# A change to a kernel

A Trainium2 kernel in raw Bass. Each change is traced through the code before it is run; then its result is given, and at the end why.

## The inputs

The reference program's inputs, by name, type and shape:

~~~text
x: float32 [8, 256, 128]
ctx_1024: float32 [8, 64, 128]
mask_SxS2_if1: int32 [256, 64]
mask_BxS2_bk0: bool [8, 64]
L0_xattn_w_sim: float32 [384]
L0_xattn_b_sim: float32 [1]
L0_xattn_W_qv: float32 [512, 128]
L0_xattn_b_qv: float32 [128]
L0_ffn_gate_w: float32 [128, 8]
L0_ffn_gate_b: float32 [8]
L0_ffn_w1: float32 [8, 128, 512]
L0_ffn_b1: float32 [8, 512]
L0_ffn_w2: float32 [8, 512, 128]
L0_ffn_b2: float32 [8, 128]
L1_xattn_Wq: float32 [128, 128]
L1_xattn_bq: float32 [128]
L1_xattn_Wk: float32 [128, 128]
L1_xattn_bk: float32 [128]
L1_xattn_Wv: float32 [128, 128]
L1_xattn_bv: float32 [128]
L1_xattn_Wo: float32 [128, 128]
L1_xattn_bo: float32 [128]
L1_ffn_bn_gamma: float32 [128]
L1_ffn_bn_beta: float32 [128]
L1_ffn_w_q: float32 [2048, 128]
L1_ffn_keys_p: float32 [8, 32, 2, 128]
L1_ffn_down: float32 [8192, 128]
L1_ffn_up: float32 [8192, 128]
L2_xattn_q_w: float32 [128, 128]
L2_xattn_q_b: float32 [128]
L2_xattn_kv_w: float32 [128, 256]
L2_xattn_kv_b: float32 [256]
L2_xattn_proj_w: float32 [128, 128]
L2_xattn_proj_b: float32 [128]
L2_ffn_router_w0: float32 [128, 32]
L2_ffn_wg0: float32 [32, 128, 64]
L2_ffn_wu0: float32 [32, 128, 64]
L2_ffn_wd0: float32 [32, 64, 128]
L2_ffn_router_w1: float32 [128, 32]
L2_ffn_wg1: float32 [32, 128, 64]
L2_ffn_wu1: float32 [32, 128, 64]
L2_ffn_wd1: float32 [32, 64, 128]
L3_xattn_Wq: float32 [128, 1024]
L3_xattn_bq: float32 [1024]
L3_xattn_Wk: float32 [128, 1024]
L3_xattn_bk: float32 [1024]
L3_xattn_Wv: float32 [128, 1024]
L3_xattn_bv: float32 [1024]
L3_xattn_Wo: float32 [1024, 128]
L3_xattn_bo: float32 [128]
L3_xattn_ln_gamma: float32 [128]
L3_xattn_ln_beta: float32 [128]
L3_ffn_gate_w: float32 [64, 128]
L3_ffn_gate_bias: float32 [64]
L3_ffn_We_gate: float32 [64, 128, 64]
L3_ffn_We_up: float32 [64, 128, 64]
L3_ffn_We_down: float32 [64, 64, 128]
L3_ffn_Ws_gate: float32 [128, 64]
L3_ffn_Ws_up: float32 [128, 64]
L3_ffn_Ws_down: float32 [64, 128]
~~~

## The kernel

This version passes the check below. Parts that the changes do not touch are left out, as marked.

~~~python
from contextlib import ExitStack
import concourse.bass as bass
from concourse import mybir
F32 = mybir.dt.float32
F32R = mybir.dt.float32r
BF16 = mybir.dt.bfloat16
I32 = mybir.dt.int32
U32 = mybir.dt.uint32
U8 = mybir.dt.uint8
ALU = mybir.AluOpType
ACT = mybir.ActivationFunctionType
AX = mybir.AxisListType
P = 128
D = 128
B, S, C = 8, 256, 64
T = B * S
NT = T // P
BLK = 512
NB = T // BLK
TPB = BLK // P
H = 16
HC = H * C
# ... lines 23 to 26 left out
E2, E3, FH = 32, 64, 64
# ... lines 28 to 31 left out
class Tally:
    def __init__(self, eng, sem):
        self.eng, self.sem, self.n = eng, sem, 0
    def mark(self, ins):
        ins.then_inc(self.sem, 1)
        self.n = self.n + 1
        return ins
    def wait(self):
        self.eng.wait_ge(self.sem, self.n)
    def settle(self, ins):
        self.mark(ins)
        self.wait()
    def enter(self, i, per):
        self.base, self.per = self.n, per
        self.n = self.base + i * per
    def leave(self, times):
# ... lines 48 to 59 stand in the diff
    with eng.Fori(1, NB - 1) as i:
        for r in range(TPB):
            step(i * TPB + r, r, i)
    for n in range(NT - TPB, NT):
        step(n, n % TPB, NB - 1)
COLS = {}
ROWS = {}
def _place(table, names):
    at = 0
# ... lines 69 to 76 left out
class Core:
    def __init__(self, nc, ctx, dram):
        self.nc, self.ctx, self.dram = nc, ctx, dram
        self.own_sems, self.last_sems = [], []
        self.offset = {}
        def sb(name, shape, dt=F32):
            self.offset[name] = nc.sbuf_base
            return ctx.enter_context(nc.sbuf_tensor(name, shape, dt))
        self.X = sb("X", [P, NT, D])
        self.XN = sb("XN", [P, NT, D])
        self.XT = sb("XT", [P, T])
        self.RA = sb("RA", [P, 12288])
        self.RB = sb("RB", [P, 16384])
        self.RC = sb("RC", [P, 8448])
        self.RW = sb("RW", [P, 4096])
        self.identf = sb("identf", [P, P])
# ... lines 93 to 99 stand in the diff
        self.before = sb("before", [P, G3 * G3])
        self.gates = sb("gates", [P, 2 * E2 + E3])
        self.eps = sb("eps", [P, 1])
        self.cols = sb("cols", [P, NCOLS])
        self.rows = sb("rows", [P, NROWS])
        self.ctxT = sb("ctxT", [P, B * C])
        self.stats = sb("stats", [P, NT, 6])
        self.mom = sb("mom", [P, 8, NT])
        self.region = {"RA": self.RA, "RB": self.RB, "RC": self.RC, "RD": self.RD}
        self.PS = ctx.enter_context(nc.psum_tensor("PS", [P, 8, BLK], F32))
        self.PB = self.PS[:].bitcast(BF16)
    def rounded(self, name, region, at, width, partitions=P):
        return self.nc.alloc_sbuf_tensor_at(name, [partitions, width], F32R, offset=self.offset[region] + 4 * at)[:]
    def sem(self, name):
        self.own_sems.append(self.nc.alloc_semaphore(name=name))
        return self.own_sems[-1]
    def lasting_sem(self, name):
        return self.ctx.enter_context(self.nc.semaphore(name))
    def clear_last(self, pool):
        if self.last_sems:
            self.nc.clear_and_free_semaphores(self.last_sems)
        self.last_sems, self.own_sems = self.own_sems, []
    def col(self, name, k=0):
        at, _ = COLS[name]
        return self.cols[:, at + k:at + k + 1]
    def row(self, name):
        at, width = ROWS[name]
        return self.rows[:, at:at + width]
def over(ap, axis, n):
    ap = ap.unsqueeze(axis)
    shape = list(ap.shape)
    shape[axis] = n
    return ap.broadcast_to(shape)
class Norm:
    def __init__(self, k, name, src, turn=True, counted=False):
        self.k, self.src, self.turn = k, src, turn
        self.counted = counted
        self.var_ready = k.sem(f"{name}_var_ready")
        self.std_ready = k.sem(f"{name}_std_ready")
        self.xn_ready = k.sem(f"{name}_xn_ready")
        self.xt_turned = k.sem(f"{name}_xt_turned")
        self.xt_ready = k.sem(f"{name}_xt_ready")
def count_tile(dve, k, src, t, added, n, paced):
    dve.wait_ge(added, n)
    if paced is not None and not isinstance(n, int):
        dve.sem_inc(paced, 1)
    return dve.bn_stats(k.stats[:, t, :], src[:, t, :])
def norm_vector(dve, k, nm, own, loaded=None, between=None):
    st, mom = k.stats, k.mom
# ... lines 149 to 168 left out
def norm_scalar(act, k, nm, first=None, high=None):
# ... lines 170 to 181 left out
    def __init__(self, k, name, src, region, at, counted=False):
        super().__init__(k, name, src, counted=counted)
        self.XH, self.XL = k.rounded(f"{name}_x_high", region, at, T), k.rounded(f"{name}_x_rest", "XN", 0, T)
        self.xh_ready, self.xl_ready = k.sem(f"{name}_xh_ready"), k.sem(f"{name}_xl_ready")
# ... lines 186 to 193 left out
def norm_tensor(pe, k, nm, behind=None):
    for t in range(NT):
        pe.wait_ge(nm.xn_ready, t + 1)
        mm = pe.transpose(k.PS[:, t // TPB, bass.ts(t % TPB, P)], k.XN[:, t, :], k.identf[:])
# ... lines 198 to 204 left out
    nc, dram = k.nc, k.dram
    k.made, k.zeroed = k.lasting_sem("constants_made"), k.lasting_sem("zeroed")
# ... lines 207 to 210 left out
    k.att_loaded, k.keys_loaded = k.lasting_sem("att_loaded"), k.lasting_sem("keys_loaded")
    k.l2f_loaded, k.l3x_loaded = k.lasting_sem("l2f_loaded"), k.lasting_sem("l3x_loaded")
    k.l3f_loaded, k.l3d_loaded = k.lasting_sem("l3f_loaded"), k.lasting_sem("l3d_loaded")
# ... lines 214 to 228 left out
        def _(sp):
            xv = dram["x"].rearrange("(t p) d -> p t d", p=P)
            for q in range(NB):
                sp.dma_start(k.X[:, 4 * q:4 * q + 4, :], xv[:, 4 * q:4 * q + 4, :]).then_inc(k.x_loaded[q], 16)
        @block.gpsimd
        def _(pool):
            own = Tally(pool, k.made)
            own.settle(pool.memset(k.identf[:], 0.0))
            own.settle(pool.affine_select(out=k.identf[:], in_=k.identf[:], compare_op=ALU.not_equal, fill=1.0,
                                          base=0, pattern=[[-1, P]], channel_multiplier=1))
def loads(sp, k):
    dram = k.dram
# ... lines 241 to 245 left out
    sp.dma_start(k.ctxK, dram["ctxK"]).then_inc(k.l0x_loaded, 16)
    sp.dma_start(k.Wqv, dram["Wqv"]).then_inc(k.l0x_loaded, 16)
    sp.dma_start(k.W1_0, dram["w1_0"]).then_inc(k.w1_loaded, 16)
    sp.dma_start(k.W2_0, dram["w2_0"]).then_inc(k.l0f_loaded, 16)
    sp.dma_start(k.b2_0, dram["b2_0"]).then_inc(k.l0f_loaded, 16)
    sp.dma_start(k.gw0, dram["gw0"]).then_inc(k.l0f_loaded, 16)
    for n in range(2):
        sp.dma_start(k.Wa[n], dram[f"wa{n + 1}"]).then_inc(k.att_loaded, 16)
    sp.dma_start(k.mask1, dram["mask1"]).then_inc(k.att_loaded, 16)
    sp.dma_start(k.RC[:, 7936:8064].bitcast(I32),
                 dram["mask2"].broadcast_to([P, B * C // 4])).then_inc(k.att_loaded, 16)
    sp.dma_start(k.RC[:, 0:2048], dram["w_q"]).then_inc(k.keys_loaded, 16)
    sp.dma_start(k.RC[:, 2048:2560], dram["keysT"]).then_inc(k.keys_loaded, 16)
    sp.dma_start(k.RC[:, 2560:3584], dram["downT"]).then_inc(k.keys_loaded, 16)
    sp.dma_start(k.RC[:, 3584:4608], dram["up"]).then_inc(k.keys_loaded, 16)
# ... lines 261 to 267 stand in the diff
    dve.tensor_scalar(k.mask1_add, k.mask1, 0, FAR, ALU.is_equal, ALU.mult).then_inc(k.masks_made, 1)
    dve.tensor_scalar(k.mask2_add, k.mask2, 0, FAR, ALU.not_equal, ALU.mult).then_inc(k.masks_made, 1)
def constants(pool, k, own):
    own.settle(pool.iota(k.iota[:], pattern=[[1, E2]], base=0, channel_multiplier=0,
                         allow_small_or_imprecise_dtypes=True))
# ... lines 273 to 279 stand in the diff
                                  base=P // H - 1, pattern=[[P // H, H]], channel_multiplier=-1))
    own.settle(pool.tensor_tensor(k.head8[:], k.head16[:, 0:H // 2], k.head16[:, H // 2:], ALU.add))
# ... lines 282 to 289 stand in the diff
class Pieces:
    def __init__(self, k, name, region, at, pieces, rows=P):
        self.pieces = []
        for n, (width, rest_region, rest_at) in enumerate(pieces):
            self.pieces.append((k.region[region][0:rows, at:at + width],
                                k.rounded(f"{name}_high{n}", region, at, width, rows),
# ... lines 296 to 302 left out
    def pair(self, at, width=P):
        return self.cut(at, width)[1:]
class Split:
    def __init__(self, k, name):
        self.rounded, self.subtracted = k.sem(f"{name}_rounded"), k.sem(f"{name}_subtracted")
        self.ready, self.paced = k.sem(f"{name}_parts_split"), k.sem(f"{name}_paced")
    def round(self, act, span):
        whole, high, rest = span
        act.activation(rest, whole, ACT.Copy).then_inc(self.rounded, 1)
    def subtract(self, pool, n, span):
        whole, high, rest = span
        pool.wait_ge(self.rounded, n + 1)
        pool.sem_inc(self.paced, 1)
        pool.tensor_tensor(rest, whole, rest, ALU.subtract).then_inc(self.subtracted, 1)
    def finish(self, act, n, span):
        whole, high, rest = span
        act.wait_ge(self.subtracted, n + 1)
        act.sem_inc(self.paced, 1)
        act.activation(high, whole, ACT.Copy).then_inc(self.ready, 1)
def keep_busy(pe, k, bank, times):
    for _ in range(times):
        pe.matmul(k.PS[:, bank, 0:P], k.identf[:], k.identf[:], start=True, stop=True)
def similarity_attention(k):
    nc, PS, RB = k.nc, k.PS, k.RB
    nm = Norm(k, "l0x", k.X)
# ... lines 328 to 334 left out
    vec, gps = k.sem("l0x_vector"), k.sem("l0x_gpsimd")
    w_ready, sim_ready = k.sem("l0x_w_ready"), k.sem("l0x_sim_ready")
    max_ready, shifted, exped = k.sem("l0x_max_ready"), k.sem("l0x_shifted"), k.sem("l0x_exped")
# ... lines 338 to 342 left out
    out_done, biased, x_added = k.sem("l0x_out_done"), k.sem("l0x_biased"), k.sem("l0x_x_added")
# ... lines 344 to 360 left out
    SIM, MT, BC, HC = 4, 6, 6, 7
# ... lines 362 to 365 left out
        def _(sp):
            loads(sp, k)
# ... lines 368 to 516 left out
    def __init__(self, gate, up, down, bias=0.0, spread=None, fresh=True):
        self.gate, self.up, self.down, self.bias = gate, up, down, bias
        self.spread, self.fresh = spread, fresh
        self.rows = gate[0].shape[1]
# ... lines 521 to 526 left out
    def __init__(self, k, name, pieces, width, loaded, count):
        super().__init__(k, name)
        self.pieces, self.width, self.loaded, self.count = pieces, width, loaded, count
    def span(self, i, r):
        return tuple(a[:, bass.ts(i, self.width)] for a in self.pieces[r])
class Later(Split):
    def __init__(self, k, name, first, jobs, needs):
        super().__init__(k, name)
        self.first, self.jobs, self.needs = first, jobs, needs
    def need(self, pe, what, c):
        if (what, c) in self.needs:
            pe.wait_ge(self.ready, self.needs[what, c])
class Experts:
    GATE, UP, ACC, TURN = 0, 2, 6, 7
    def __init__(self, k, name, passes, func, nm, ring, later=None):
        self.k, self.passes, self.func = k, passes, func
        self.nm, self.XH, self.XL, self.later = nm, nm.XH, nm.XL, later
        region, at = ring
# ... lines 545 to 556 left out
        self.out_added = k.sem(f"{name}_out_added")
        self.paced, self.paced_count = k.sem(f"{name}_paced"), k.sem(f"{name}_paced_count")
# ... lines 559 to 607 left out
    k, K, PS = e.k, e.K, e.k.PS
    def down(j, c, st):
        pe.wait_ge(e.hidden_ready, j * K + c + 1)
        rows = slice(0, st.rows)
        product3(pe, PS[:, e.ACC, :], st.down, (e.HIGH[c][rows, :], e.REST[c][rows, :]),
                 start=(c == 0 and extra is None), stop=(c == K - 1)).then_inc(e.down_done, 1)
    def turn():
        for r in range(TPB):
            mm = pe.transpose(PS[:, e.TURN, bass.ts(r, P)], e.OT[:, bass.ts(r, P)], k.identf[:])
        mm.then_inc(e.out_turned, 1)
    def block(j, i, g, steps, before):
        first = isinstance(j, int) and j == 0
# ... lines 620 to 660 left out
    PS, K = e.k.PS, e.K
# ... lines 662 to 690 left out
def experts_vector(dve, e, count=True):
    k, PS, K = e.k, e.k.PS, e.K
# ... lines 693 to 731 left out
def experts_sync(sp, e, r, between=None):
# ... lines 733 to 736 left out
    for at, (g, i, c, n) in enumerate(e.spread_steps()):
# ... lines 738 to 742 left out
        first, count = e.passes[g][c].spread
        rows = over(r.kept[first:first + count, bass.ts(i, BLK)], 0, P // count)
# ... lines 745 to 758 left out
class Route:
    LOGITS, TURN = 4, 4
    def __init__(self, k, name, experts, groups):
        self.k, self.E, self.G, self.R = k, experts, groups, NT * groups
        n = NT * groups * experts
        RB = k.RB
        self.rows = lambda at: RB[:, at:at + n].rearrange("p (r e) -> p r e", e=experts)
        self.L, self.W, self.T1, self.T2 = (self.rows(at) for at in (0, 1024, 2048, 3072))
        self.top = RB[:, 5632:5632 + 8 * self.R].rearrange("p (r j) -> p r j", j=8)
        self.at = RB[:, 5888:5888 + 8 * self.R].bitcast(U32).rearrange("p (r j) -> p r j", j=8)
# ... lines 769 to 771 left out
        self.kept = k.nc.dram_tensor(f"{name}_kept", (groups * experts, T), F32, kind="Internal").ap()
        self.kept_ready = [k.sem(f"{name}_kept_ready{q}") for q in range(NB)]
        self.logits_ready = k.sem(f"{name}_logits_ready")
        self.shifted = k.sem(f"{name}_route_shifted")
        self.exped = k.sem(f"{name}_route_exped")
# ... lines 777 to 784 left out
        mm = pe.matmul(r.logits[:, bass.ts(t, w)], k.XT[:, bass.ts(t, P)], gate, start=True, stop=True)
# ... lines 786 to 822 left out
        mm = pe.transpose(k.PS[0:r.G * r.E, r.TURN + t // TPB, bass.ts(t % TPB, P)], w, k.identf[:])
# ... lines 824 to 829 left out
def gelu_experts(k):
    nm, r = SplitNorm(k, "l0f", k.X, "RB", 8320, counted=True), Route(k, "l0f", E0, 1)
# ... lines 832 to 836 left out
    vec = k.sem("l0f_vector")
    def bias2(pe, i):
        pe.matmul(k.PS[:, ex.ACC, :], k.b2_0, r.WT[:, bass.ts(i, BLK)], start=True, stop=False)
    with k.nc.Block() as block:
        @block.sync
        def _(sp):
            experts_sync(sp, ex, r)
        @block.gpsimd
        def _(pool):
            k.clear_last(pool)
            experts_gpsimd(pool, ex)
        @block.vector
        def _(dve):
            own = Tally(dve, vec)
            nm.vector(dve, own)
            route_top2(dve, k, r, own, k.row("gate_b"), renormalise=True)
            experts_vector(dve, ex)
        @block.scalar
        def _(act):
            norm_scalar(act, k, nm, high=nm.high)
            route_exp(act, r)
            act.preload_act_table(ex.func)
            experts_scalar(act, ex, r)
        @block.tensor
        def _(pe):
# ... lines 862 to 1164 stand in the diff
    s = lambda what: k.sem(f"l{n}x_{what}")
    vec, gps, bv_loaded = s("vector"), s("gpsimd"), s("bv_loaded")
    v_ready, v_biased, v_placed, k_ready, k_placed = s("v_ready"), s("v_biased"), s("v_placed"), s("k_ready"), s("k_placed")
    bk_masked, q_ready, q_stored, biased = s("bk_masked"), s("q_ready"), s("q_stored"), s("biased")
    score_ready, shifted, exped, p_turned, p_stored = s("score_ready"), s("shifted"), s("exped"), s("p_turned"), s("p_stored")
    pv_ready, scaled, out_ready, out_added = s("pv_ready"), s("scaled"), s("out_ready"), s("out_added")
    wq, wk, wv, wo = (wa[:, m, :] for m in range(4))
# ... lines 1172 to 1174 left out
    QT = RB[:, 6144:8192]
    SS = [RB[:, 8192 + HC * r:8192 + HC * (r + 1)] for r in range(4)]
    PT = [RB[:, 12288 + HC * r:12288 + HC * (r + 1)] for r in range(2)]
    rec = [RB[:, 14336 + P * r:14336 + P * (r + 1)] for r in range(2)]
    oT = [RB[:, 14592 + P * r:14592 + P * (r + 1)] for r in range(2)]
    Vb = RB[:, 14848:15872].rearrange("p (b t e) -> p b t e", b=B, t=4)
    bv = k.RW[:, 0:D]
    top = [k.RW[:, 128 + H * r:128 + H * (r + 1)] for r in range(2)]
    masked_bk = k.RW[:, 160:160 + H // 2]
    TURN, PV, OUT, KB = 4, 6, 7, 7
    score = [PS[:, 2 * r:2 * r + 2, :].rearrange("p a f -> p (a f)") for r in range(2)]
    turn_ps = PS[:, TURN:TURN + 2, :].rearrange("p a f -> p (a f)")
    v_ps = turn_ps.rearrange("p (b t e) -> p b t e", b=B, t=4)
    heads = lambda a: a.rearrange("p (h c) -> p h c", c=C)
    scale = (D // H) ** -0.5
    with nc.Block() as block:
        @block.sync
        def _(sp):
            sp.dma_start(bv, k.dram[f"bv{n}"].broadcast_to([P, D])).then_inc(bv_loaded, 16)
            if before:
                before(sp)
# ... lines 1196 to 1254 left out
            def store_q(q):
                act.wait_ge(q_ready, q + 1)
                act.activation(QT[:, bass.ts(q, BLK)], PS[:, PV + q % 2, :], ACT.Identity,
                               bias=k.col(f"bq{n}")).then_inc(q_stored, 1)
# ... lines 1259 to 1263 left out
            def exp(t):
                act.wait_ge(shifted, t + 1)
                act.activation(SS[t % 4], SS[t % 4], ACT.Exp, scale=scale).then_inc(exped, 1)
# ... lines 1267 to 1375 left out
def product_keys(k):
    nc, PS, RA, RB, RC = k.nc, k.PS, k.RA, k.RB, k.RC
    nm = Norm(k, "l1f", k.X, counted=True)
    s = lambda what: k.sem(f"l1f_{what}")
    vec, paced = s("vector"), s("paced")
# ... lines 1381 to 1385 left out
    m_ready, out_ready, out_added = s("m_ready"), s("out_ready"), s("out_added")
# ... lines 1387 to 1400 left out
    mv, bstd, brstd, scale, shift, tmp = (k.mom[:, j, 0:2] for j in range(6))
    OUT, SP, Z, WF = 6, 7, 6, 7
# ... lines 1403 to 1441 left out
            def add_out(n):
                dve.wait_ge(out_ready, n + 1)
                dve.tensor_tensor(k.X[:, n, :], k.X[:, n, :], PS[:, OUT, 0:D], ALU.add).then_inc(out_added, 1)
# ... lines 1445 to 1591 left out
    ahead = Ahead(k, "l2f_first", [k.l2f_first.cut(at, n // 4) for at in range(0, n, n // 4)], n // 16,
                  k.l2f_loaded, 96)
    narrow_attention(k, 2, k.Wa[1], k.mask2_add, False, before=load, ahead=ahead)
def silu_experts(k):
    nm, r = SplitNorm(k, "l2f", k.X, "RB", 8320, counted=True), Route(k, "l2f", E2, 2)
# ... lines 1597 to 1612 left out
    vec = k.sem("l2f_vector")
    with k.nc.Block() as block:
# ... lines 1615 to 1624 left out
        def _(pool):
            k.clear_last(pool)
            experts_gpsimd(pool, ex)
# ... lines 1628 to 1634 left out
        def _(act):
# ... lines 1636 to 1640 left out
        def _(pe):
            norm_tensor(pe, k, nm, behind=lambda b: route_logits(pe, k, r, nm, k.gates[:, 0:2 * E2], b))
            experts_tensor(pe, ex, r)
class PostNorm:
    def __init__(self, k):
        self.k, self.nm, self.shifted = k, Norm(k, "l3y", k.XN, turn=False, counted=True), k.sem("l3y_shifted")
    def vector(self, dve, own, out_added):
        k = self.k
        dve.wait_ge(out_added, NT)
        norm_vector(dve, k, self.nm, own)
        dve.wait_ge(self.nm.xn_ready, NT)
        own.settle(dve.tensor_tensor(k.XN[:], k.XN[:], over(k.row("ln_gamma"), 1, NT), ALU.mult))
        dve.wait_ge(self.shifted, 1)
        dve.tensor_tensor(k.X[:], k.X[:], k.XN[:], ALU.add)
    def scalar(self, act):
        norm_scalar(act, self.k, self.nm)
    def gpsimd(self, pool):
# ... lines 1658 to 1685 stand in the diff
    groups = lambda a: full(a).rearrange("p (g e) -> p g e", e=GE)
    four = lambda a: full(a).rearrange("p (t g h) -> p t g h", g=G3, h=G3)
    small = k.RB[:, 8320:8320 + 8 * NT * G3].rearrange("p (n g) -> p n g", n=8)
    total, rank, low = (small[:, n, :] for n in range(3))
    pg = lambda a: a.rearrange("p (t g) -> p t g", g=G3)
    dve.wait_ge(r.exped, 1)
# ... lines 1692 to 1731 left out
    nm, r = SplitNorm(k, "l3f", k.X, "RA", 5376), Route(k, "l3f", E2, 2)
# ... lines 1733 to 1737 left out
    pair = lambda at: k.l3f_first.pair(at) if at < 7168 else tail.pair(at - 7168)
# ... lines 1739 to 1751 left out
    vec = k.sem("l3f_vector")
# ... lines 1753 to 1767 left out
        def _(pool):
            k.clear_last(pool)
            later.subtract(pool, 0, later.first[0])
            experts_gpsimd(pool, ex)
# ... lines 1772 to 1788 left out
        def _(pe):
            norm_tensor(pe, k, nm, behind=lambda b: route_logits(pe, k, r, nm, k.gates[:, 2 * E2:2 * E2 + E3], b))
            experts_tensor(pe, ex, r)
# ... lines 1792 to 1841 left out
    col = lambda z: z.reshape(-1, P).T
# ... lines 1843 to 1858 left out
    dram = {}
    for name, a in arrays.items():
        dram[name] = nc.dram_tensor(f"in_{name}", a.shape, _mybir.dt.from_np(a.dtype), kind="ExternalInput").ap()
# ... lines 1862 to 1865 left out
~~~

## The check

Each version is built for the chip and then run in the instruction-level simulator with its race detector on. The run must end, and the outputs must be finite and agree with the reference within bounds. A version can fail by a data race, a semaphore race, a deadlock, NaN or inf, wrong values, a read of memory that it has not written, or a refusal by the build. The simulator fills memory that was never written with NaN and refuses most reads of bytes that still belong to an earlier tile. The race detector takes semaphore waits and drains, with what follows from them, as order. Queue order serves between TensorE's matmuls and transposes, except in the row-tile case below; on another engine it does not order a compute instruction's write after an earlier compute instruction's read, whatever the distance. It also counts as data races, when nothing orders them, two engines on one PSUM bank and 32-partition quadrant, reads included; two matmuls from different row tiles of one tiling mode into one bank and quadrant; and two Pool instructions in which different Q7 cores both read or both write the same 16 partitions, the cores being counted from each operand's start partition. A wait on an engine's compute instruction covers its earlier compute instructions. Most reads of SBUF or PSUM bytes last written under another tensor's name are refused, padding included.

## Change 1, to the kernel above

~~~diff
--- before.py
+++ after.py
@@ -48,12 +48,6 @@
         self.n = self.base + times * self.per
 def known(n, least):
     return not isinstance(n, int) or n >= least
-def rolled(eng, total, unroll, step):
-    for n in range(unroll):
-        step(n, n)
-    with eng.Fori(1, total // unroll) as i:
-        for r in range(unroll):
-            step(i * unroll + r, r)
 def run_tiles(eng, step):
     for n in range(TPB):
         step(n, n, 0)
@@ -93,7 +87,6 @@
         self.identb = sb("identb", [P, P], BF16)
         self.RD = sb("RD", [P, 3584])
         self.head16 = sb("head16", [P, H])
-        self.head2 = sb("head2", [P, 2])
         self.head8 = sb("head8", [P, H // 2])
         self.vmask = sb("vmask", [P, 2, 32])
         self.iota = sb("iota", [P, E2])
@@ -261,7 +254,6 @@
 def fills(dve, k):
     dve.memset(k.eps[:], EPS).then_inc(k.zeroed, 1)
     dve.memset(k.head16[:], 1.0).then_inc(k.zeroed, 1)
-    dve.memset(k.head2[:], 0.0).then_inc(k.zeroed, 1)
     dve.memset(k.vmask[:], 0.0).then_inc(k.zeroed, 1)
 def additive_masks(dve, k):
     dve.wait_ge(k.att_loaded, 64)
@@ -273,7 +265,7 @@
     own.settle(pool.memset(k.identb[:], 0.0))
     own.settle(pool.affine_select(out=k.identb[:], in_=k.identb[:], compare_op=ALU.not_equal, fill=1.0, base=0,
                                   pattern=[[-1, P]], channel_multiplier=1))
-    pool.wait_ge(k.zeroed, 4)
+    pool.wait_ge(k.zeroed, 3)
     own.settle(pool.affine_select(out=k.head16[:], in_=k.head16[:], compare_op=ALU.is_ge, fill=0.0, base=0,
                                   pattern=[[-(P // H), H]], channel_multiplier=1))
     own.settle(pool.affine_select(out=k.head16[:], in_=k.head16[:], compare_op=ALU.is_ge, fill=0.0,
@@ -282,8 +274,6 @@
     for s in range(2):
         for u in range(2):
             own.settle(pool.memset(k.vmask[64 * s:64 * s + 64, u, 8 * (2 * u + s):8 * (2 * u + s) + 8], 1.0))
-    own.settle(pool.memset(k.head2[0:64, 0:1], 1.0))
-    own.settle(pool.memset(k.head2[64:P, 1:2], 1.0))
     own.settle(pool.memset(k.before[:], 1.0))
     own.settle(pool.affine_select(out=k.before[:], in_=k.before[:], compare_op=ALU.is_gt, fill=0.0, base=0,
                                   pattern=[[1, G3], [-1, G3]], channel_multiplier=0))
@@ -862,303 +852,6 @@
             pe.wait_ge(k.l0f_loaded, 48)
             norm_tensor(pe, k, nm, behind=lambda b: route_logits(pe, k, r, nm, k.gw0, b))
             experts_tensor(pe, ex, r, extra=bias2)
-class Heads:
-    def __init__(self, name, chunks, wq, wk, wv, wo, bq, bk, bv, scale, head_mask, QT, VT,
-                 spare, bk_all, counted, mask=None, per_tile=False, ahead=None):
-        self.counted, self.ahead = counted, ahead
-        self.name, self.chunks, self.spare, self.bk_all = name, chunks, spare, bk_all
-        self.wq, self.wk, self.wv, self.wo = wq, wk, wv, wo
-        self.bq, self.bk, self.bv, self.scale = bq, bk, bv, scale
-        self.head_mask, self.QT, self.VT = head_mask, QT, VT
-        self.mask, self.per_tile = mask, per_tile
-def heads_attention(k, hd, bias_row, weights_loaded, before=None, after=None, late=None):
-    nc, PS = k.nc, k.PS
-    nm = Norm(k, hd.name, k.X, counted=hd.counted)
-    target = k.XN if after else k.X
-    s = lambda what: k.sem(f"{hd.name}_{what}")
-    vec = s("vector")
-    k_ready, v_ready, v_biased, bk_masked = s("k_ready"), s("v_ready"), s("v_biased"), s("bk_masked")
-    k_masked, paced = (s("k_masked_vector"), s("k_masked_scalar")), s("paced")
-    v_spread, vw_ready, vw_stored = s("v_spread"), s("vw_ready"), s("vw_stored")
-    q_ready, q_stored, score_ready, shifted = s("q_ready"), s("q_stored"), s("score_ready"), s("shifted")
-    exped, summed, normed, p_turned, p_stored = s("exped"), s("summed"), s("normed"), s("p_turned"), s("p_stored")
-    out_ready, out_added, biased = s("out_ready"), s("out_added"), s("biased")
-    NC, HPC = hd.chunks, H // hd.chunks
-    Kall = k.RB[:, 0:8192].rearrange("p (b h c) -> p b h c", b=B, h=H)
-    Kflat = k.RB[:, 0:8192].rearrange("p (b n) -> p b n", b=B)
-    VW = k.RB[:, 8192:16384].rearrange("p (b c n) -> p b c n", b=B, n=D)
-    VWflat = k.RB[:, 8192:16384].rearrange("p (b n) -> p b n", b=B)
-    SS = hd.spare + [k.RW[:, bass.ts(r, HC)] for r in range(2)]
-    PT = k.RW[:, 2 * HC:3 * HC]
-    VM = SS[2:4]
-    small = k.RW[:, 3 * HC:]
-    top, tot, rec = ([small[:, at + H * r:at + H * (r + 1)] for r in range(4)] for at in (512, 576, 640))
-    PTB, OUT, Q = 4, 6, 7
-    score = [PS[:, 2 * r:2 * r + 2, :].rearrange("p a f -> p (a f)") for r in range(2)]
-    vw_ps = [PS[:, 4 + 2 * r:6 + 2 * r, :].rearrange("p a f -> p (a f)") for r in range(2)]
-    turn_ps = PS[:, PTB:PTB + 2, :].rearrange("p a f -> p (a f)")
-    masked_bk = small[:, 704:704 + H]
-    key_jobs = [(c, range(HPC)) for c in range(NC)] if NC > 1 else [(0, range(0, H // 2)), (0, range(H // 2, H))]
-    key_bank = lambda n: PS[:, n % 2, :].rearrange("p (b c) -> p b c", b=B)
-    JOBS = max(1, NC // 2)
-    CPJ = NC // JOBS
-    def query_bank(b, j, ahead):
-        return Q if not ahead else 2 + j % 2 if b == 0 else Q - j % 2
-    with nc.Block() as block:
-        if before is not None:
-            @block.sync
-            def _(sp):
-                before(sp)
-                if late:
-                    late(sp, out_added)
-        @block.vector
-        def _(dve):
-            own = Tally(dve, vec)
-            dve.tensor_tensor(masked_bk.rearrange("p (n h) -> p n h", n=NC), over(hd.bk_all, 2, HPC),
-                              over(hd.head_mask, 1, NC), ALU.mult).then_inc(bk_masked, 1)
-            norm_vector(dve, k, nm, own)
-            if after:
-                dve.wait_ge(nm.xt_turned, NB)
-            dve.wait_ge(nm.xn_ready, NT)
-            dve.tensor_tensor(target[:], target[:], over(k.row(bias_row), 1, NT), ALU.add).then_inc(biased, 1)
-            for n, (c, heads) in enumerate(key_jobs):
-                if n % 2 == 0:
-                    dve.wait_ge(k_ready, n + 1)
-                    for h in heads:
-                        ins = dve.tensor_scalar(Kall[:, :, c * HPC + h, :], key_bank(n), hd.bk(c),
-                                                hd.head_mask[:, h:h + 1], ALU.add, ALU.mult)
-                    ins.then_inc(k_masked[0], 1)
-            def add_out(n):
-                dve.wait_ge(out_ready, n + 1)
-                x = target[:, n, :]
-                dve.tensor_tensor(x, x, PS[:, OUT, 0:D], ALU.add).then_inc(out_added, 1)
-            def total(n, r):
-                dve.wait_ge(exped, n + 1)
-                own.settle(dve.tensor_reduce(tot[r], SS[r].rearrange("p (h c) -> p h c", c=C), AX.X, ALU.add))
-                dve.reciprocal(rec[r], tot[r]).then_inc(summed, 1)
-            def step(n, r):
-                dve.wait_ge(score_ready, n + 1)
-                if isinstance(n, int) and n == 2:
-                    dve.wait_ge(vw_ready, B)
-                if known(n, 4):
-                    dve.wait_ge(p_turned, n - 3)
-                sv = score[r % 2].rearrange("p (h c) -> p h c", c=C)
-                own.settle(dve.tensor_reduce(top[r], sv, AX.X, ALU.max))
-                dve.tensor_tensor(SS[r].rearrange("p (h c) -> p h c", c=C), sv, over(top[r], 2, C),
-                                  ALU.subtract).then_inc(shifted, 1)
-                if known(n, 1):
-                    total(n - 1, (r - 1) % 4)
-                if isinstance(n, int) and n == 3:
-                    dve.wait_ge(biased, 1)
-                if known(n, 3):
-                    add_out(n - 3)
-                if known(n, 4):
-                    count_tile(dve, k, target, n - 4, out_added, n - 3, paced)
-            for n in range(4):
-                step(n, n)
-            with dve.Fori(1, NT // 4) as i:
-                own.enter(i - 1, 8)
-                for r in range(4):
-                    step(i * 4 + r, r)
-            own.leave(NT // 4 - 1)
-            total(NT - 1, 3)
-            for n in range(NT - 3, NT):
-                add_out(n)
-                count_tile(dve, k, target, n - 1, out_added, n, paced)
-            own.settle(count_tile(dve, k, target, NT - 1, out_added, NT, paced))
-            if after:
-                after.vector(dve, own, out_added)
-        @block.scalar
-        def _(act):
-            def store_values():
-                act.preload_act_table(ACT.Exp)
-                for c in range(NC):
-                    act.wait_ge(v_ready, c + 1)
-                    act.activation(hd.VT[:, c, :], PS[:, 6 + c % 2, :], ACT.Identity,
-                                   bias=hd.bv(c)).then_inc(v_biased, 1)
-            def store_vw(b):
-                act.wait_ge(vw_ready, b + 1)
-                act.activation(VWflat[:, b, :], vw_ps[b % 2], ACT.Copy).then_inc(vw_stored, 1)
-            norm_scalar(act, k, nm, first=store_values)
-            act.wait_ge(bk_masked, 1)
-            for n, (c, heads) in enumerate(key_jobs):
-                if n % 2:
-                    act.wait_ge(k_ready, n + 1)
-                    for h in heads:
-                        at = c * HPC + h
-                        ins = act.activation(Kall[:, :, at, :], key_bank(n), ACT.Identity,
-                                             bias=masked_bk[:, at:at + 1], scale=hd.head_mask[:, h:h + 1])
-                    ins.then_inc(k_masked[1], 1)
-            def store_q(b, slot, j, ahead=False):
-                act.wait_ge(q_ready, b * JOBS + j + 1)
-                bank = query_bank(b, j, ahead)
-                for c in range(CPJ):
-                    ins = act.activation(hd.QT[slot][:, j * CPJ + c, :], PS[:, bank, bass.ts(c, S)], ACT.Identity,
-                                         bias=hd.bq(j * CPJ + c))
-                ins.then_inc(q_stored, 1)
-            def exp(n, r):
-                act.wait_ge(shifted, n + 1)
-                act.activation(SS[r], SS[r], ACT.Exp, scale=hd.scale).then_inc(exped, 1)
-            def step(n, r, ahead):
-                for b, slot, j in ahead:
-                    store_q(b, slot, j)
-                act.wait_ge(p_turned, n + 1)
-                if known(n, 1):
-                    act.wait_ge(out_ready, n)
-                act.activation(PT, turn_ps, ACT.Copy).then_inc(p_stored, 1)
-                if not isinstance(n, int) or n + 2 < NT:
-                    exp(n + 2, (r + 2) % 4)
-                if hd.ahead:
-                    if not isinstance(n, int) or n + 2 < NT:
-                        hd.ahead.round(act, hd.ahead.span(step.i + (r + 2) // 4, (r + 2) % 4))
-                    hd.ahead.finish(act, n, hd.ahead.span(step.i, r))
-            for j in range(JOBS):
-                store_q(0, 0, j, ahead=True)
-            for b in range(B):
-                store_vw(b)
-                if b in (2, 4):
-                    exp(b // 2 - 1, b // 2 - 1)
-            for j in range(JOBS):
-                store_q(1, 1, j, ahead=True)
-            if hd.ahead:
-                act.wait_ge(hd.ahead.loaded, hd.ahead.count)
-                for r in range(2):
-                    hd.ahead.round(act, hd.ahead.span(0, r))
-            attention_steps(act, step, JOBS)
-            if after:
-                after.scalar(act)
-        @block.gpsimd
-        def _(pool):
-            k.clear_last(pool)
-            pool.wait_ge(v_biased, NC)
-            def spread_values(b, r):
-                if known(b, 2):
-                    pool.wait_ge(vw_ready, b - 1)
-                if NC == 1:
-                    v = over(hd.VT[:, 0, bass.ts(b, C)], 1, H)
-                    m = over(hd.head_mask, 2, C)
-                    o = VM[r].rearrange("p (h c) -> p h c", c=C)
-                else:
-                    v = over(hd.VT[:, :, bass.ts(b, C)], 2, HPC)
-                    m = over(over(hd.head_mask, 1, NC), 3, C)
-                    o = VM[r].rearrange("p (n h c) -> p n h c", h=HPC, c=C)
-                pool.tensor_tensor(o, v, m, ALU.mult).then_inc(v_spread, 1)
-            rolled(pool, B, 2, spread_values)
-            with pool.Fori(0, NT // 4) as i:
-                for r in range(4):
-                    pool.wait_ge(summed, i * 4 + r + 1)
-                    sv = SS[r].rearrange("p (h c) -> p h c", c=C)
-                    pool.tensor_tensor(sv, sv, over(rec[r], 2, C), ALU.mult).then_inc(normed, 1)
-                    if hd.ahead:
-                        hd.ahead.subtract(pool, i * 4 + r, hd.ahead.span(i, r))
-            if after:
-                after.gpsimd(pool)
-        @block.tensor
-        def _(pe):
-            for sm, n in weights_loaded:
-                pe.wait_ge(sm, n)
-            for c in range(NC):
-                if c >= 2:
-                    pe.wait_ge(v_biased, c - 1)
-                pe.matmul(PS[:, 6 + c % 2, :], hd.wv(c), k.ctxT[:], start=True, stop=True).then_inc(v_ready, 1)
-            def value_products(b):
-                pe.wait_ge(v_spread, b + 1)
-                if b >= 2:
-                    pe.wait_ge(vw_stored, b - 1)
-                for c in range(8):
-                    mm = pe.matmul(vw_ps[b % 2][:, bass.ts(c, D)], VM[b % 2][:, bass.ts(c, P)], hd.wo(c),
-                                   start=True, stop=True)
-                mm.then_inc(vw_ready, 1)
-            norm_tensor(pe, k, nm)
-            pe.wait_ge(nm.xt_ready, 2)
-            for n, (c, heads) in enumerate(key_jobs):
-                if n >= 2:
-                    pe.wait_ge(k_masked[n % 2], n // 2)
-                pe.matmul(PS[:, n % 2, :], hd.wk(c), k.ctxT[:], start=True, stop=True).then_inc(k_ready, 1)
-            pe.wait_ge(nm.xt_ready, NB)
-            def make_q(b, slot, j, ahead=False):
-                if not ahead:
-                    pe.wait_ge(q_stored, b * JOBS + j)
-                elif j >= 2:
-                    pe.wait_ge(q_stored, b * JOBS + j - 1)
-                bank = query_bank(b, j, ahead)
-                for c in range(CPJ):
-                    mm = pe.matmul(PS[:, bank, bass.ts(c, S)], hd.wq(j * CPJ + c), k.XT[:, bass.ts(b, S)],
-                                   start=True, stop=True)
-                mm.then_inc(q_ready, 1)
-            def scores(n, b, r):
-                pe.wait_ge(q_stored, (b + 1) * JOBS)
-                q = lambda c, slot=r // 2: hd.QT[slot][:, c, bass.ts(r % 2, P)]
-                to = score[r % 2]
-                if known(n, 2):
-                    pe.wait_ge(shifted, n - 1)
-                masked = hd.mask is not None
-                if NC == 1:
-                    for half in range(2):
-                        mm = pe.matmul(to[:, bass.ts(half, BLK)], q(0), Kflat[:, b, bass.ts(half, BLK)],
-                                       start=True, stop=not masked)
-                        if masked:
-                            m = hd.mask[:, r % 2, :] if hd.per_tile else hd.mask[:, b, :]
-                            mm = pe.matmul(to[:, bass.ts(half, BLK)].rearrange("p (h c) -> p h c", c=C),
-                                           k.identb[:], over(m, 1, H // 2), start=False, stop=True)
-                else:
-                    for c in range(NC):
-                        mm = pe.matmul(to[:, bass.ts(c, P)], q(c), Kflat[:, b, bass.ts(c, P)], start=True, stop=True)
-                mm.then_inc(score_ready, 1)
-            def turn(n, r):
-                pe.wait_ge(normed, n + 1)
-                if known(n, 1):
-                    pe.wait_ge(p_stored, n)
-                for c in range(8):
-                    mm = pe.transpose(turn_ps[:, bass.ts(c, P)], SS[r][:, bass.ts(c, P)], k.identf[:])
-                mm.then_inc(p_turned, 1)
-            def output(n, b):
-                pe.wait_ge(p_stored, n + 1)
-                if known(n, 1):
-                    pe.wait_ge(out_added, n)
-                for c in range(8):
-                    mm = pe.matmul(PS[:, OUT, 0:D], PT[:, bass.ts(c, P)], VW[:, b, c, :],
-                                   start=(c == 0), stop=(c == 7))
-                mm.then_inc(out_ready, 1)
-            def step(n, r, ahead):
-                if not isinstance(n, int) or n + 2 < NT:
-                    scores(n + 2, step.b0 + (r + 2) // 2, (r + 2) % 4)
-                for job in ahead[:1]:
-                    make_q(*job)
-                turn(n, r)
-                for job in ahead[1:]:
-                    make_q(*job)
-                if known(n, 1):
-                    output(n - 1, step.b0 + (r - 1) // 2)
-            for j in range(JOBS):
-                make_q(0, 0, j, ahead=True)
-            for b in (0, 1):
-                value_products(b)
-            for sm in k_masked:
-                pe.wait_ge(sm, len(key_jobs) // 2)
-            scores(0, 0, 0)
-            scores(1, 0, 1)
-            for b in range(2, B):
-                value_products(b)
-            pe.wait_ge(vw_stored, B)
-            for j in range(JOBS):
-                make_q(1, 1, j, ahead=True)
-            attention_steps(pe, step, JOBS)
-            output(NT - 1, B - 1)
-def attention_steps(eng, step, jobs):
-    def ahead(b, r):
-        share = range(0, (jobs + 1) // 2) if r % 2 == 0 else range((jobs + 1) // 2, jobs)
-        return [(b + 2 + r // 2, r // 2, j) for j in share]
-    for n in range(4):
-        step.b0, step.i = 0, 0
-        step(n, n, ahead(0, n))
-    with eng.Fori(1, NT // 4 - 1) as i:
-        step.b0, step.i = i * 2, i
-        for r in range(4):
-            step(i * 4 + r, r, ahead(i * 2, r))
-    for r in range(4):
-        step.b0, step.i = B - 2, NT // 4 - 1
-        step(NT - 4 + r, r, [])
 def narrow_attention(k, n, wa, mask, per_tile, before=None, ahead=None):
     nc, PS, RB = k.nc, k.PS, k.RB
     nm = Norm(k, f"l{n}x", k.X, counted=(n == 1))
@@ -1658,28 +1351,228 @@
         k = self.k
         pool.tensor_tensor(k.X[:], k.X[:], over(k.row("ln_beta"), 1, NT), ALU.add).then_inc(self.shifted, 1)
 def attention_3(k):
-    def load(sp):
-        sp.wait_ge(k.keys_loaded, 64)
-        sp.wait_ge(k.att_loaded, 64)
-        sp.dma_start(k.RC[:, 0:4096], k.dram["wg3"]).then_inc(k.l3f_loaded, 16)
-        sp.dma_start(k.RC[:, 4096:8192], k.dram["wu3"]).then_inc(k.l3f_loaded, 16)
-        sp.dma_start(k.RC[:, 8192:8256], k.dram["wgs3"]).then_inc(k.l3f_loaded, 16)
-        sp.dma_start(k.RC[:, 8256:8320], k.dram["wus3"]).then_inc(k.l3f_loaded, 16)
-        sp.dma_start(k.RC[0:FH, 8320:8448], k.dram["wds3"]).then_inc(k.l3f_loaded, 16)
-    w = [k.RA[:, bass.ts(n, 1024)] for n in range(4)]
-    chunk = lambda a: lambda c: a[:, bass.ts(c, P)]
-    QT = [k.RA[:, bass.ts(2 + r, 2048)].rearrange("p (c q) -> p c q", c=8) for r in range(2)]
-    VT = k.RA[:, 8192:12288].rearrange("p (c n) -> p c n", c=8)
+    nc, PS, RA, RB, RW = k.nc, k.PS, k.RA, k.RB, k.RW
+    nm, post = Norm(k, "l3x", k.X, counted=True), PostNorm(k)
+    s = lambda what: k.sem(f"l3x_{what}")
+    vec, biased = s("vector"), s("biased")
+    v_ready, v_stored, k_ready, k_stored = s("v_ready"), s("v_stored"), s("k_ready"), s("k_stored")
+    vw_ready, vw_stored = s("vw_ready"), (s("vw_stored_scalar"), s("vw_stored_vector"))
+    q_ready, q_stored, score_ready, shifted = s("q_ready"), s("q_stored"), s("score_ready"), s("shifted")
+    exped, summed, normed, p_turned, p_stored = s("exped"), s("summed"), s("normed"), s("p_turned"), s("p_stored")
+    out_ready, out_added = s("out_ready"), s("out_added")
+    wq, wk, wv, wo = (RA[:, bass.ts(n, 1024)].rearrange("p (c m) -> p c m", c=8) for n in range(4))
+    KT = RB[:, 0:4096].rearrange("p (c n) -> p c n", c=8)
+    VT = RB[:, 4096:8192].rearrange("p (c n) -> p c n", c=8)
+    VW = RB[:, 8192:16384].rearrange("p (b j d) -> p b j d", b=B, d=D)
+    QT = [RA[:, 4096 + 2048 * r:6144 + 2048 * r].rearrange("p (c q) -> p c q", c=8) for r in range(2)]
+    SS = [RA[:, 1024:2048], RA[:, 2048:3072], RW[:, 0:HC], RW[:, HC:2 * HC]]
+    PT = RW[:, 2 * HC:3 * HC]
+    top, tot, rec = ([RW[:, at + H * r:at + H * (r + 1)] for r in range(4)] for at in (3584, 3648, 3712))
+    TURN, OUT, Q = 4, 6, 7
+    pair = lambda n: PS[:, n:n + 2, :].rearrange("p a f -> p (a f)")
+    score, turn_ps, vw_ps = [pair(0), pair(2)], pair(TURN), [pair(4), pair(6)]
+    heads = lambda a: a.rearrange("p (h c) -> p h c", c=C)
+    JOBS = 4
+    query_bank = lambda b, j: 6 + j % 2 if b < 2 else Q
     k.l3f_first = Pieces(k, "l3f_first", "RC", 0, [(3584, "RA", 8192), (3584, "RD", 0)])
     ahead = Ahead(k, "l3f_first", [k.l3f_first.cut(at, 1792) for at in range(0, 7168, 1792)], 448, k.l3f_loaded, 80)
-    hd = Heads("l3x", 8, chunk(w[0]), chunk(w[1]), chunk(w[2]), chunk(w[3]),
-               lambda c: k.col("bq3", c), lambda c: k.col("bk3", c), lambda c: k.col("bv3", c),
-               64 ** -0.5, k.head2[:], QT, VT, w[1:3],
-               k.cols[:, COLS["bk3"][0]:COLS["bk3"][0] + 8], counted=True, ahead=ahead)
-    def load_down(sp, out_added):
-        sp.wait_ge(out_added, NT)
-        sp.dma_start(k.RB[:, 12288:16384], k.dram["wd3"]).then_inc(k.l3d_loaded, 16)
-    heads_attention(k, hd, "bo3", [(k.l3x_loaded, 64)], before=load, after=PostNorm(k), late=load_down)
+    with nc.Block() as block:
+        @block.sync
+        def _(sp):
+            sp.wait_ge(k.keys_loaded, 64)
+            sp.wait_ge(k.att_loaded, 64)
+            sp.dma_start(k.RC[:, 0:4096], k.dram["wg3"]).then_inc(k.l3f_loaded, 16)
+            sp.dma_start(k.RC[:, 4096:8192], k.dram["wu3"]).then_inc(k.l3f_loaded, 16)
+            sp.dma_start(k.RC[:, 8192:8256], k.dram["wgs3"]).then_inc(k.l3f_loaded, 16)
+            sp.dma_start(k.RC[:, 8256:8320], k.dram["wus3"]).then_inc(k.l3f_loaded, 16)
+            sp.dma_start(k.RC[0:FH, 8320:8448], k.dram["wds3"]).then_inc(k.l3f_loaded, 16)
+            sp.wait_ge(out_added, NT)
+            sp.dma_start(k.RB[:, 12288:16384], k.dram["wd3"]).then_inc(k.l3d_loaded, 16)
+        @block.vector
+        def _(dve):
+            own = Tally(dve, vec)
+            norm_vector(dve, k, nm, own)
+            dve.wait_ge(nm.xt_turned, NB)
+            dve.wait_ge(nm.xn_ready, NT)
+            dve.tensor_tensor(k.XN[:], k.XN[:], over(k.row("bo3"), 1, NT), ALU.add).then_inc(biased, 1)
+            def add_out(t):
+                dve.wait_ge(out_ready, t + 1)
+                if t == 0:
+                    dve.wait_ge(biased, 1)
+                dve.tensor_tensor(k.XN[:, t, :], k.XN[:, t, :], PS[:, OUT, 0:D], ALU.add).then_inc(out_added, 1)
+            def total(t):
+                dve.wait_ge(exped, t + 1)
+                own.settle(dve.tensor_reduce(tot[t % 4], heads(SS[t % 4]), AX.X, ALU.add))
+                dve.reciprocal(rec[t % 4], tot[t % 4]).then_inc(summed, 1)
+            for t in range(NT):
+                dve.wait_ge(score_ready, t + 1)
+                if t >= 4:
+                    dve.wait_ge(p_turned, t - 3)
+                own.settle(dve.tensor_reduce(top[t % 4], heads(score[t % 2]), AX.X, ALU.max))
+                dve.tensor_tensor(heads(SS[t % 4]), heads(score[t % 2]), over(top[t % 4], 2, C),
+                                  ALU.subtract).then_inc(shifted, 1)
+                if t < 2:
+                    for b in ((1,), (3, 5, 7))[t]:
+                        dve.wait_ge(vw_ready, b + 1)
+                        dve.tensor_copy(VW[:, b].rearrange("p j d -> p (j d)"), vw_ps[1]).then_inc(vw_stored[1], 1)
+                if t >= 1:
+                    total(t - 1)
+                if t >= 3:
+                    add_out(t - 3)
+                if t >= 4:
+                    own.mark(count_tile(dve, k, k.XN, t - 4, out_added, t - 3, None))
+            total(NT - 1)
+            for t in range(NT - 3, NT):
+                add_out(t)
+                own.mark(count_tile(dve, k, k.XN, t - 1, out_added, t, None))
+            own.settle(count_tile(dve, k, k.XN, NT - 1, out_added, NT, None))
+            post.vector(dve, own, out_added)
+        @block.scalar
+        def _(act):
+            act.wait_ge(nm.var_ready, 1)
+            act.activation(k.mom[:, 6, :], k.mom[:, 4, :], ACT.Sqrt, bias=k.eps[:, 0:1],
+                           scale=1.0 / D).then_inc(nm.std_ready, 1)
+            act.preload_act_table(ACT.Exp)
+            for c in range(8):
+                act.wait_ge(v_ready, c + 1)
+                act.activation(VT[:, c, :], PS[:, 4 + c % 2, :], ACT.Identity,
+                               bias=k.col("bv3", c)).then_inc(v_stored, 1)
+                act.wait_ge(k_ready, c + 1)
+                act.activation(KT[:, c, :], PS[:, 6 + c % 2, :], ACT.Identity,
+                               bias=k.col("bk3", c)).then_inc(k_stored, 1)
+            for q in range(NB):
+                act.wait_ge(nm.xt_turned, q + 1)
+                act.activation(k.XT[:, bass.ts(q, BLK)], PS[:, q, :], ACT.Copy).then_inc(nm.xt_ready, 1)
+            def store_q(b, j):
+                act.wait_ge(q_ready, b * JOBS + j + 1)
+                for c in range(2):
+                    ins = act.activation(QT[b % 2][:, 2 * j + c, :], PS[:, query_bank(b, j), bass.ts(c, S)],
+                                         ACT.Identity, bias=k.col("bq3", 2 * j + c))
+                ins.then_inc(q_stored, 1)
+            def exp(t):
+                act.wait_ge(shifted, t + 1)
+                act.activation(SS[t % 4], SS[t % 4], ACT.Exp, scale=64 ** -0.5).then_inc(exped, 1)
+            for j in range(JOBS):
+                store_q(0, j)
+            for b in range(0, B, 2):
+                act.wait_ge(vw_ready, b + 1)
+                act.activation(VW[:, b].rearrange("p j d -> p (j d)"), vw_ps[0], ACT.Copy).then_inc(vw_stored[0], 1)
+                if b == 2:
+                    exp(0)
+            exp(1)
+            for j in range(JOBS):
+                store_q(1, j)
+            act.wait_ge(ahead.loaded, ahead.count)
+            for t in range(2):
+                ahead.round(act, ahead.span(0, t))
+            for t in range(NT):
+                if t // 2 + 2 < B:
+                    for j in (2 * (t % 2), 2 * (t % 2) + 1):
+                        store_q(t // 2 + 2, j)
+                act.wait_ge(p_turned, t + 1)
+                if t >= 1:
+                    act.wait_ge(out_ready, t)
+                act.activation(PT, turn_ps, ACT.Copy).then_inc(p_stored, 1)
+                if t + 2 < NT:
+                    exp(t + 2)
+                    ahead.round(act, ahead.span((t + 2) // 4, (t + 2) % 4))
+                ahead.finish(act, t, ahead.span(t // 4, t % 4))
+            post.scalar(act)
+        @block.gpsimd
+        def _(pool):
+            k.clear_last(pool)
+            for t in range(NT):
+                pool.wait_ge(summed, t + 1)
+                pool.tensor_tensor(heads(SS[t % 4]), heads(SS[t % 4]), over(rec[t % 4], 2, C),
+                                   ALU.mult).then_inc(normed, 1)
+                ahead.subtract(pool, t, ahead.span(t // 4, t % 4))
+            post.gpsimd(pool)
+        @block.tensor
+        def _(pe):
+            pe.wait_ge(k.l3x_loaded, 64)
+            for c in range(8):
+                if c >= 2:
+                    pe.wait_ge(v_stored, c - 1)
+                pe.matmul(PS[:, 4 + c % 2, :], wv[:, c, :], k.ctxT[:], start=True, stop=True).then_inc(v_ready, 1)
+                if c >= 2:
+                    pe.wait_ge(k_stored, c - 1)
+                pe.matmul(PS[:, 6 + c % 2, :], wk[:, c, :], k.ctxT[:], start=True, stop=True).then_inc(k_ready, 1)
+            norm_tensor(pe, k, nm)
+            def make_q(b, j):
+                if b == 0 and j >= 2:
+                    pe.wait_ge(q_stored, j - 1)
+                if b == 1 and j >= 2:
+                    pe.wait_ge(q_stored, JOBS + j - 1)
+                if b >= 2:
+                    pe.wait_ge(q_stored, b * JOBS + j)
+                for c in range(2):
+                    mm = pe.matmul(PS[:, query_bank(b, j), bass.ts(c, S)], wq[:, 2 * j + c, :],
+                                   k.XT[:, bass.ts(b, S)], start=True, stop=True)
+                mm.then_inc(q_ready, 1)
+            def scores(t):
+                b = t // 2
+                if t >= 2:
+                    pe.wait_ge(shifted, t - 1)
+                for c in range(8):
+                    pe.wait_ge(q_stored, b * JOBS + c // 2 + 1)
+                    for h in range(2):
+                        rows = slice(64 * h, 64 * h + 64)
+                        mm = pe.matmul(score[t % 2][:, BLK * h + C * c:BLK * h + C * (c + 1)],
+                                       QT[b % 2][rows, c, bass.ts(t % 2, P)], KT[rows, c, bass.ts(b, C)],
+                                       start=True, stop=True)
+                mm.then_inc(score_ready, 1)
+            def fold(b):
+                if b >= 2:
+                    pe.wait_ge(vw_stored[b % 2], b // 2)
+                for jj in range(4):
+                    for h in range(2):
+                        for half in range(2):
+                            rows, j, c = slice(64 * h, 64 * h + 64), 4 * h + jj, 2 * jj + half
+                            mm = pe.matmul(vw_ps[b % 2][64 * half:64 * half + 64, bass.ts(j, D)],
+                                           VT[rows, c, bass.ts(b, C)], wo[rows, c, :], start=True, stop=True)
+                mm.then_inc(vw_ready, 1)
+            def turn(t):
+                pe.wait_ge(normed, t + 1)
+                if t >= 1:
+                    pe.wait_ge(p_stored, t)
+                for c in range(8):
+                    mm = pe.transpose(turn_ps[:, bass.ts(c, P)], SS[t % 4][:, bass.ts(c, P)], k.identf[:])
+                mm.then_inc(p_turned, 1)
+            def output(t):
+                pe.wait_ge(p_stored, t + 1)
+                if t >= 1:
+                    pe.wait_ge(out_added, t)
+                for j in range(8):
+                    mm = pe.matmul(PS[:, OUT, 0:D], PT[:, bass.ts(j, P)], VW[:, t // 2, j, :],
+                                   start=(j == 0), stop=(j == 7))
+                mm.then_inc(out_ready, 1)
+            pe.wait_ge(k_stored, 8)
+            pe.wait_ge(nm.xt_ready, 1)
+            for j in range(JOBS):
+                make_q(0, j)
+            pe.wait_ge(nm.xt_ready, NB)
+            fold(0)
+            scores(0)
+            scores(1)
+            pe.wait_ge(q_stored, JOBS)
+            for b in range(1, B):
+                fold(b)
+            for m in range(2):
+                pe.wait_ge(vw_stored[m], B // 2)
+            for j in range(JOBS):
+                make_q(1, j)
+            for t in range(NT):
+                if t + 2 < NT:
+                    scores(t + 2)
+                jobs = (2 * (t % 2), 2 * (t % 2) + 1) if t // 2 + 2 < B else ()
+                for j in jobs[:1]:
+                    make_q(t // 2 + 2, j)
+                turn(t)
+                for j in jobs[1:]:
+                    make_q(t // 2 + 2, j)
+                if t >= 1:
+                    output(t - 1)
+            output(NT - 1)
 def route_grouped(dve, k, r, own):
     full = lambda a: a.rearrange("p r e -> p (r e)")
     tokens = lambda a: full(a).rearrange("p (t e) -> p t e", e=E3)
~~~

### Trace

1. The diff, hunk by hunk.
- `rolled` goes.
- The SBUF tensor `head2` [P,2] goes.
- Its memset in `fills` goes, so `zeroed` receives three increments.
- `constants` waits for 3 instead of 4.
- The two `head2` memsets on Pool go.
- `Heads`, `heads_attention` and `attention_steps` go.
- `attention_3` is rewritten: K and V in RB 0:8192, VW in RB 8192:16384, QT in RA 4096:8192, SS in RA 1024:3072 and RW 0:2048, PT in RW 2048:3072. All eight banks, new semaphores, loops unrolled over 16 tiles, matmuls on 64-row tiles.

2. Is a removed name still used? `head2` was printed only in its fills and in the old `attention_3`. `rolled` was called only in `heads_attention`. Hidden lines cannot be checked. The printed `zeroed` fills are now eps, head16 and vmask, so `wait_ge(k.zeroed, 3)` is met exactly.

3. Layout of heads. `scores` writes column 512h + 64c for rows 64h of chunk c, so group g = 8h + c. `turn` block j holds groups 2j and 2j+1, that is h = j//4 and c = 2(j%4) + half. `fold` uses `j, c = 4 * h + jj, 2 * jj + half` and writes output partitions 64*half. For j=5: h=1, jj=1, c=2 and 3, which are groups 10 and 11. These agree. VT[rows,c] against `wo[rows, c, :]` contracts the 64 features of one head, as the old masked product did. All eight j and both halves are written, so the copies read full banks.

4. Row tiles. Can tiles 0 and 64 meet in one bank? In `scores`, h=0 spans columns 0:512 of the pair (first bank) and h=1 spans 512:1024 (second). In `fold`, j=0..3 comes from h=0 and fills the first bank, while j=4..7 comes from h=1 and fills the second. Row tile and bank move together. The two column tiles in `fold` share a row tile and have disjoint partitions. Operand starts 0/64 match on both sides, and the output starts at 0/64. One increment stands on the last matmul; the Trainium skill's TensorE page states that matmuls complete in program order even when packed, so it covers the h=0 bank too.

5. `start=True` on many matmuls in one bank clears bits over the bank but not data, by the skill's PSUM page. Each score and fold product is a single matmul, so no partial sum is lost. `output` accumulates alone in bank 6.

6. Projection banks. V uses 4/5 and K uses 6/7; at c=2 PE waits `v_stored` 1 and `k_stored` 1, and at c=7 both wait 6. ACT alternates V then K in PE's order, so there is no cycle. Transposes use banks 0 to 3. `k_stored` 8 precedes `make_q(0, j)` in 6/7; j=2 waits `q_stored` 1 and j=3 waits 2. XT block 0 covers tokens 0:512, so `xt_ready` 1 suffices for b=0. `xt_ready` 4 precedes scores in banks 0 to 3.

7. Fold banks. fold(0) writes 4/5 after `k_stored` 8, which follows all V stores on ACT. fold(1) writes 6/7 after `q_stored` 4. fold(2) waits `vw_stored[0]` 1, fold(3) waits `vw_stored[1]` 1, fold(6) and fold(7) wait 3. After fold(7), PE waits 4 on both, which frees 4 to 7 and completes VW. make_q(1,2) then waits `q_stored` 5.

8. Can start-up block? DVE at t=0 needs score_ready 1, then copies b=1. At t=1 it needs score_ready 2, which PE issued before fold(1), then copies b=3, 5, 7. ACT copies b=0, 2, does exp(0) on `shifted` 1, then 4, 6, exp(1) and store_q(1). Fold b needs only the copy of b-2, so both chains advance. total(0) needs exped 1, given during ACT's b=2.

9. Trip t=0. PE: scores(2) waits shifted 1 and q_stored up to 8; make_q(2,0) waits 8 on bank 7; turn(0) waits normed 1; make_q(2,1) waits q_stored 9. ACT takes q_ready 9, then 10 after turn(0), which needs only exp(0), DVE and Pool. Pool's normed 1 precedes subtract(0), so ACT's later rounding is not in that chain.

10. Middle trip t=6. PE: scores(8) needs q_stored 20, given by ACT at trips 4 and 5; turn(6) needs normed 7 from total(6) at DVE trip 7, whose exp(6) came at ACT trip 4. output(5) waits p_stored 6 and out_added 5, which is add_out(4) at DVE trip 7. ACT trip 6 waits out_ready 6, given by output(5), which asks ACT only for p_stored 6. The chain closes.

11. Last trips. At t≥12 no queries remain. total(15) runs in DVE's tail after add_out(12), which needs out_ready 13 from PE trip 13. turn(15) then needs normed 16. output(14) needs out_added 14 and output(15) needs 15, both from the tail. Counts end at 16.

12. Buffer reuse. QT[0] for b=2 is overwritten after q_ready 9, issued after scores(1), so its readers are done. QT[1] for b=3 follows scores(3). SS[0] and SS[1] overwrite wk and wv only after score_ready, later than all K and V products; wq and wo are untouched. SS[t%4] at t≥4 waits `p_turned` t-3, covering turn(t-4) and Pool's read of rec. total(15) reuses rec[3] after p_turned 12. `top` and `tot` rewrites follow `own.settle` waits that cover older reads. PT waits out_ready t. Score pairs wait shifted t-1.

13. XN and statistics. The bias add waits `xt_turned` 4 and `xn_ready` 16; add_out(0) waits `biased`. count_tile(t-4) waits out_added t-3, and the tail counts 12, 13, 14 and 15. With `paced` None, integer n needs no increment. `own.mark` raises vec and the tally together, so later settles match.

14. Names and loads. KT, VT and VW are written through RB before reading. The split rest goes to RA 8192:11776 and RD 0:3584, which no new tensor shares. wd3 enters RB 12288:16384 after out_added 16, hence after the last VW read. Pool sees only SBUF operands.

15. The inline Sqrt replaces `norm_scalar`, whose body is left out; it gives one `std_ready` on `var_ready` 1, then four `xt_ready`. Its equality with the hidden version cannot be settled here.

16. Weighing: no printed line leads to a fault. The riskiest new access is the pair of 64-row tiles writing one score pair, closed by `score[t % 2][:, BLK * h + C * c:BLK * h + C * (c + 1)]`, which gives each row tile its own bank. Residual risk lies in hidden users of `zeroed` and the hidden norm lines. The forecast is a pass.

Verdict before the run: it passes the check (chance of passing: 82 in 100).

### Result

The version passed the check. It also gave the right result on a Trainium2 chip.

## Why change 1 passed

A near version deadlocked:

~~~text
DeadlockException: Deadlock detected!
simulate(): machine quiescent with 65 timeline(s) still parked — deadlock:
  core 0 I-10683: parked on SemWait { wait: SyncWait { sync_type: semaphore, id: 152, ant_name: Some("l3x_out_added"), wait_mode: sem_ge_imm, wait_value: Some(16), wait_reg: None }, receive_overhead_ns: 0 }
  core 0 I-10723: parked on SemWait { wait: SyncWait { sync_type: semaphore, id: 135, ant_name: Some("l3x_vw_ready"), wait_mode: sem_ge_imm, wait_value: Some(6), wait_reg: None }, receive_overhead_ns: 7 }
[cut]
~~~

From that version to this one:

~~~diff
--- before.py
+++ after.py
@@ -1413,5 +1413,5 @@
                                   ALU.subtract).then_inc(shifted, 1)
                 if t < 2:
-                    for b in range(2 * t + 1, B, 4):
+                    for b in ((1,), (3, 5, 7))[t]:
                         dve.wait_ge(vw_ready, b + 1)
                         dve.tensor_copy(VW[:, b].rearrange("p j d -> p (j d)"), vw_ps[1]).then_inc(vw_stored[1], 1)
~~~

The easiest place to break is the start-up order of the VW copies on VectorE. `fold` alternates `vw_ps[0]` and `vw_ps[1]` and gates reuse with `pe.wait_ge(vw_stored[b % 2], b // 2)`, so fold(5) needs `vw_stored[1]` at 2, which means that the copies of b=1 and b=3 are done.

In the passing version, `for b in ((1,), (3, 5, 7))[t]:` copies b=1 at t=0 and then 3, 5, 7 at t=1, which is fold order. Trip t=1 first needs `score_ready` 2, and PE issues scores(1) before fold(1), so that wait cannot depend on a later copy.

The near version's `range(2 * t + 1, B, 4)` gives 1, 5 at t=0 and 3, 7 at t=1. After b=1, VectorE waits for `l3x_vw_ready` 6, as the message shows. fold(5) waits for `vw_stored[1]` at 2, and every copy that could give the second increment stands behind that wait on the same engine. The printed wait on `l3x_out_added` 16 is the sync queue before `wd3`, a consequence. PE's park at fold(5) is likely, since the message is cut.

The deciding rule comes from the code: copies must be issued in the order in which the bank pair is refilled. The row-tile hazard is closed separately by the column offset `BLK * h`, and in `fold` by `j = 4 * h + jj`.

The trace in hindsight. The forecast was right. Step 8 decided it: it names the VectorE copies as b=1, then 3, 5, 7, sees that scores(1) precedes fold(1), and notes that each fold needs only the copy of b-2; with step 7's counts (fold(3) waits for 1, fold(7) for 3) this closes the cycle that the near version has. Step 15 rested on left-out lines of `norm_scalar`, and step 2 left hidden users of the removed names open; the clean result shows that neither brought a fault, though not that the inline lines equal the hidden ones. Step 4's row-tile argument also held in the race detector and gave the right result on the chip.

To carry over. When two engines share the evacuation of alternating PSUM bank pairs and one engine's copies are spread over loop trips, list the copies in that engine's issue order and check that none waits for a product gated on a copy issued later on it.
